# A change to a kernel

A Trainium2 kernel in raw Bass. Each change is traced through the code before it is run; then its result is given, and at the end why.

## The inputs

The reference program's inputs, by name, type and shape:

~~~text
L0_attn_hidden_states: float32 [4, 256, 512]
L0_attn_w_q_down: float32 [512, 192]
L0_attn_w_q_up_nope: float32 [192, 4096]
L0_attn_w_q_up_rope: float32 [192, 2048]
L0_attn_w_kv_down: float32 [512, 64]
L0_attn_w_k_rope: float32 [512, 64]
L0_attn_w_uk: float32 [4096, 64]
L0_attn_w_uv: float32 [4096, 64]
L0_attn_w_out: float32 [4096, 512]
L0_ffn_qweight_gu: uint32 [64, 2752]
L0_ffn_qzeros_gu: uint32 [4, 344]
L0_ffn_scales_gu: float32 [4, 2752]
L0_ffn_g_idx_gu: int32 [512]
L0_ffn_qweight_down: uint32 [172, 512]
L0_ffn_qzeros_down: uint32 [10, 64]
L0_ffn_scales_down: float32 [10, 512]
L0_ffn_g_idx_down: int32 [1376]
L1_attn_w_q: float32 [512, 4096]
L1_attn_w_k: float32 [512, 1024]
L1_attn_w_v: float32 [512, 1024]
L1_attn_w_o: float32 [4096, 512]
L1_attn_w_lq: float32 [512, 128]
L1_attn_w_lk: float32 [128, 4096]
L1_attn_w_lv: float32 [512, 4096]
L1_attn_w_lo: float32 [4096, 512]
L1_ffn_w1: float32 [1376, 512]
L1_ffn_w2: float32 [1376, 512]
L1_ffn_w3: float32 [512, 1376]
~~~

## The kernel

This version passes the check below. Parts that the changes do not touch are left out, as marked.

~~~python
from contextlib import ExitStack
import numpy as np
import concourse.bass as bass
from concourse import mybir
F32 = mybir.dt.float32
R32 = mybir.dt.float32r
U32 = mybir.dt.uint32
I32 = mybir.dt.int32
ALU = mybir.AluOpType
ACT = mybir.ActivationFunctionType
AX_XY = mybir.AxisListType.XY
P = 128
BATCH, SEQ, D = 4, 256, 512
TOK = BATCH * SEQ
TT = TOK // P
KT = D // P
HALF = 512
GROUPS, PER = 8, 4
# ... lines 19 to 22 left out
FT = 11
EPS = 1e-5
# ... lines 25 to 34 left out
def wait(eng, sem, value):
    if isinstance(value, int) and value <= 0:
        return
    eng.wait_ge(sem, value)
def hold(eng, passed, *waits):
    for sem, value in waits:
        wait(eng, sem, value)
    if any(not isinstance(value, int) for _, value in waits):
        eng.sem_inc(passed, 1)
# ... lines 44 to 48 left out
class Pair:
    def __init__(self, ctx, nc, name, shape):
        self.hi = ctx.enter_context(nc.sbuf_tensor(name + "_hi", shape, R32))
# ... lines 52 to 144 stand in the diff
        raw = ctx.enter_context(nc.sbuf_tensor("lq_raw", [P, KT, P], F32))
        W = Pair(ctx, nc, "lq_w", [P, KT, P])
        landed, w_hi, w_ready = sem("landed"), sem("w_hi"), sem("w_ready")
        multiplied, hi_done, lo_done = sem("multiplied"), sem("hi_done"), sem("lo_done")
        block = ctx.enter_context(nc.Block())
        @block.sync
        def _(sp):
            sp.dma_start(raw[:, :, :], w_lq.rearrange("(k p) m -> p k m", p=P)).then_inc(landed, 16)
        @block.vector
        def _(dve):
            dve.wait_ge(landed, 16)
            dve.tensor_copy(W.hi[:, :, :], raw[:, :, :]).then_inc(w_hi, 1)
            dve.wait_ge(w_hi, 1)
            dve.tensor_tensor(W.lo[:, :, :], raw[:, :, :], W.hi[:, :, :].bitcast(F32), ALU.subtract)\
               .then_inc(w_ready, 1)
            for h in range(2):
                dve.wait_ge(hi_done, h + 1)
                at = slice(h * HALF, (h + 1) * HALF)
                dve.tensor_tensor(LQ.lo[:, at], banks[h][:, :], LQ.hi[:, at].bitcast(F32), ALU.subtract)\
                   .then_inc(lo_done, 1)
        @block.scalar
        def _(act):
            for h in range(2):
                act.wait_ge(multiplied, h + 1)
                act.activation(LQ.hi[:, h * HALF:(h + 1) * HALF], banks[h][:, :], ACT.Copy)\
                   .then_inc(hi_done, 1)
        @block.tensor
        def _(pe):
            pe.wait_ge(w_ready, 1)
            for h in range(2):
                for k in range(KT):
                    last = product(pe, banks[h][:, :], W[:, k, :], XT[:, k, h * HALF:(h + 1) * HALF],
                                   k == 0, k == KT - 1)
                last.then_inc(multiplied, 1)
def latent_block(nc, XT, CQ, KC, CV, banks, w_down, cos_d, sin_d):
    N = QL + LAT + ROPE
    with ExitStack() as ctx:
        sb = lambda n, s, d: ctx.enter_context(nc.sbuf_tensor("l_" + n, s, d))
        sem = lambda n: ctx.enter_context(nc.semaphore("l_" + n))
# ... lines 184 to 186 left out
        W = Pair(ctx, nc, "l_w", [P, KT, N])
        landed, w_hi, w_ready = sem("landed"), sem("w_hi"), sem("w_ready")
        multiplied, hi_done, lo_done = sem("multiplied"), sem("hi_done"), sem("lo_done")
# ... lines 190 to 192 left out
        block = ctx.enter_context(nc.Block())
        @block.sync
        def _(sp):
            for d, s in ((raw[:, :, :], w_down.rearrange("(k p) m -> p k m", p=P)), (cos[:, :], cos_d),
                         (sin[:, :], sin_d)):
                sp.dma_start(d, s).then_inc(landed, 16)
        @block.vector
        def _(dve):
# ... lines 201 to 218 left out
            for u, (_, h, rows) in enumerate(units):
                dve.wait_ge(hi_done, u + 1)
                at = slice(h * HALF, (h + 1) * HALF)
                hi, lo = (dst[u // 2]((c, k), at) for c, k in ((CQ.hi, KC.hi), (CQ.lo, KC.lo)))
                src = banks[u][0:rows, :] if u < 4 else straight[:, h, :]
                dve.tensor_tensor(lo, src, hi.bitcast(F32), ALU.subtract)
            dve.wait_ge(hi_done, 7)
# ... lines 226 to 231 left out
        def _(act):
            for u, (_, h, rows) in enumerate(units):
                at = slice(h * HALF, (h + 1) * HALF)
                hi = dst[u // 2]((CQ.hi, KC.hi), at)
                if u < 4:
                    act.wait_ge(multiplied, u + 1)
                else:
                    act.wait_ge(rotated, h + 1)
                act.activation(hi, banks[u][0:rows, :] if u < 4 else straight[:, h, :], ACT.Copy)\
                   .then_inc(hi_done, 1)
            act.wait_ge(multiplied, 7)
            act.activation(CV.hi[:, :, LAT:2 * LAT], banks[6][:, :].rearrange("p (t r) -> p t r", t=TT), ACT.Copy)\
               .then_inc(hi_done, 1)
        @block.tensor
        def _(pe):
            pe.wait_ge(w_ready, 1)
            for u, (at, h, rows) in enumerate(units):
                for k in range(KT):
                    last = product(pe, banks[u][0:rows, :], W[:, k, at:at + rows],
                                   XT[:, k, h * HALF:(h + 1) * HALF], k == 0, k == KT - 1)
                last.then_inc(multiplied, 1)
            for t in range(TT):
                for k in range(KT):
                    last = product(pe, banks[6][:, t * LAT:(t + 1) * LAT], XT[:, k, t * P:(t + 1) * P],
                                   W[:, k, QL:QL + LAT], k == 0, k == KT - 1)
            last.then_inc(multiplied, 1)
L0_GROUPS, PAIRS = 4, 4
# ... lines 259 to 269 left out
def l0_step_units(n, last):
# ... lines 271 to 273 left out
    if n < PAIRS:
# ... lines 275 to 277 left out
    return out
def l0_units(first, last):
    out = [("W", i, 0) for i in range(PAIRS)] + [("A", 0), ("A", 1)] if first else []
# ... lines 281 to 287 stand in the diff
        sem = lambda n: ctx.enter_context(nc.semaphore("a0_" + n))
        pair = lambda n, s: Pair(ctx, nc, "a0_" + n, s)
        raw = sb("raw", [P, 2, 768], F32)
        WN = pair("wn", [P, 2, NP, QL + LAT])
        QW = pair("qw", [P, PAIRS, NP, 2, P])
        WOUT = pair("wout", [P, 2, NP, D])
        WUV = pair("wuv", [P, 2, 3, LAT])
        BH = pair("bh", [P, PAIRS, D])
# ... lines 296 to 299 left out
        mask = sb("mask", [P, P], F32)
        mask_r, ident_r = sb("mask_r", [P, P], R32), sb("ident_r", [P, P], R32)
        straight, crossed = sb("straight", [P, 2, HALF], F32), sb("crossed", [P, 2, HALF], F32)
        probs = sb("probs", [P, 2, NP * 3 * P], F32)
# ... lines 304 to 307 left out
        tables, tables_round, blank = sem("tables"), sem("tables_round"), sem("blank")
# ... lines 309 to 315 left out
        shared, scaled, turned = sem("shared"), sem("scaled"), sem("turned")
        pt_hi, pt_lo, applied, ot_hi, ot_lo = (sem("pt_hi"), sem("pt_lo"), sem("applied"), sem("ot_hi"),
                                               sem("ot_lo"))
        outputted, out_free = sem("outputted"), sem("out_free")
# ... lines 320 to 330 left out
            odd = 0 if first else n0
            names = lists(first, last)
            return {x: base + i for i, x in enumerate(names)}, {x: odd + i for i, x in enumerate(names)}
# ... lines 334 to 340 stand in the diff
            i = name[1]
            if name[0] == "W":
# ... lines 343 to 345 left out
        block = ctx.enter_context(nc.Block())
        @block.sync
        def _(sp):
            sp.dma_start(cos[:, :], cos_d).then_inc(tables, 16)
            sp.dma_start(sin[:, :], sin_d).then_inc(tables, 16)
            sp.dma_start(mask[:, :], mask_d).then_inc(tables, 16)
            def body(g, first, last):
                at, place = span("pieces", first, last, g)
                for _, name in l0_pieces(first, last):
                    kind, i, h, ahead = name
                    slot = place[name] % 2
                    wait(sp, split, at[name] - 1)
                    if kind == "NR":
                        src = w_nr[bass.ds(PAIRS * (g + ahead) + i, 1)]
                    else:
                        src = w_ou[bass.ds(NP * PAIRS * (g + ahead) + NP * i + h, 1)]
                    n = src.shape[-1]
                    sp.dma_start(raw[:, slot, 0:n], src.rearrange("a p n -> (a p) n")).then_inc(landed[slot], 16)
            groups(sp, body)
        @block.gpsimd
        def _(pool):
            def body(g, first, last):
# ... lines 368 to 370 left out
                def split_piece(name):
# ... lines 372 to 385 left out
                    for c, (cell, col, n) in enumerate(cells):
# ... lines 387 to 390 left out
                        pool.tensor_scalar(hi, src, 1.0, 1.0, ALU.mult, ALU.mult).then_inc(split_hi, 1)
                    for c, (cell, col, n) in enumerate(cells):
                        hi, lo = cell((WN.hi, QW.hi, WOUT.hi, WUV.hi)), cell((WN.lo, QW.lo, WOUT.lo, WUV.lo))
# ... lines 394 to 431 left out
        def _(act):
            def body(g, first, last):
                roped, roped_place = span("roped", first, last, g)
                number, place = span("units", first, last, g)
                def rope_high(name):
                    src = straight[:, roped_place[name] % 2, :].rearrange("p (a s) -> p a s", a=NP)
                    act.wait_ge(rope_sum, roped[name] + 1)
                    act.activation(Q.hi[:, name[1] % 2, :, :], src, ACT.Copy).then_inc(rope_hi, 1)
# ... lines 440 to 458 left out
                def probs_high(n, a):
                    act.wait_ge(turned, NP * (L0_STEPS * g + n) + a + 1)
                    if a == 0:
                        wait(act, applied, L0_STEPS * g + n)
                    act.activation(PT.hi[:, 3 * a * P:3 * (a + 1) * P], TURN[:, 0:3 * P], ACT.Copy).then_inc(pt_hi, 1)
                def out_high(n):
                    act.wait_ge(applied, L0_STEPS * g + n + 1)
                    wait(act, outputted, L0_STEPS * g + n - 1)
                    act.activation(OT.hi[:, n % 2, :], AV[:, 0:SEQ], ACT.Copy).then_inc(ot_hi, 1)
                if first:
                    for name in l0_units(True, False)[0:PAIRS + 2]:
# ... lines 470 to 480 left out
                        unit_high(name)
                if last:
# ... lines 483 to 489 stand in the diff
        def _(pe):
            pe.wait_ge(tables_round, 2)
            def body(g, first, last):
# ... lines 493 to 546 left out
                def turn(n, a):
# ... lines 548 to 552 left out
                    last_.then_inc(turned, 1)
# ... lines 554 to 606 left out
        def _(dve):
            dve.memset(crossed[0:LAT, :, :], 0.0)
            dve.memset(WUV.hi[:, :, 1, :].bitcast(F32), 0.0)
            dve.memset(WUV.lo[:, :, 1, :].bitcast(F32), 0.0).then_inc(blank, 1)
            dve.wait_ge(tables, 48)
            dve.tensor_copy(mask_r[:, :], mask[:, :]).then_inc(tables_round, 1)
            dve.tensor_copy(ident_r[:, :], ident[:, :]).then_inc(tables_round, 1)
            def body(g, first, last):
# ... lines 615 to 617 left out
                def rotate(name):
# ... lines 619 to 626 left out
                    dve.tensor_tensor(two(crossed[mid:P, slot, :]), two(bank[LAT:mid, :]), wide(sin[LAT:mid, :]),
                                      ALU.mult).then_inc(rope_crossed, 1)
# ... lines 629 to 644 left out
                def shares(n):
                    dve.wait_ge(exped, NC * (L0_STEPS * g + n + 1))
                    dve.reciprocal(share[:, n % 2, :], total[:, n % 2, :]).then_inc(shared, 1)
                def probs_low(n, a):
                    at = slice(3 * a * P, 3 * (a + 1) * P)
                    dve.wait_ge(pt_hi, NP * (L0_STEPS * g + n) + a + 1)
                    dve.tensor_tensor(PT.lo[:, at], TURN[:, 0:3 * P], PT.hi[:, at].bitcast(F32), ALU.subtract)\
                       .then_inc(pt_lo, 1)
# ... lines 653 to 656 left out
                def add_output(n):
                    b = n % L0_STEPS // PAIRS
                    dve.wait_ge(outputted, L0_STEPS * g + n + 1)
                    for t in range(2):
                        dve.tensor_tensor(X[:, 2 * b + t, :], OUT[t][:, :], X[:, 2 * b + t, :], ALU.add)\
                           .then_inc(out_free, 1)
                if first:
                    for name in l0_units(True, False)[0:PAIRS + 2]:
                        rotate(name) if name[0] == "A" else plain_low(name)
                for n in range(L0_STEPS):
                    units = l0_step_units(n, last)
                    peaks(n)
                    for name in units:
# ... lines 670 to 696 stand in the diff
             (3, ("WO", 2, 1)), (4, ("WO", 3, 0)), (4, ("WO", 3, 1))]
L1_AHEAD = [(11, ("QL", 0)), (12, ("VK", 0)), (12, ("VK", 1)), (13, ("VK", 2)), (13, ("VK", 3)), (14, ("QL", 1)),
# ... lines 699 to 726 left out
def code_on_act():
    out = []
    for i, step in enumerate(CODE_STEP):
        mates = [x for x, other in enumerate(CODE_STEP) if other == step]
# ... lines 731 to 737 stand in the diff
        sb = lambda n, s, d: ctx.enter_context(nc.sbuf_tensor("a1_" + n, s, d))
        sem = lambda n: ctx.enter_context(nc.semaphore("a1_" + n))
# ... lines 740 to 743 left out
        WO = pair("wo", [P, PER, 2, D])
        QK = pair("qk", [P, 6, SEQ])
        VL = pair("vl", [P, 2, 2, VLW])
# ... lines 747 to 757 stand in the diff
        nf_acc, nf_term = sb("nf_acc", [P, 2, LARGEST], F32), sb("nf_term", [P, CODE_RING, LARGEST], F32)
        nf_top, nf_safe, nf_inv = sb("nf_top", [P, 2, 9], F32), sb("nf_safe", [P, 9], F32), sb("nf_inv", [P, 9], F32)
# ... lines 760 to 763 left out
        tables, tables_round = sem("tables"), sem("tables_round")
# ... lines 765 to 771 left out
        shared, scaled, turned = sem("shared"), sem("scaled"), sem("turned")
        pt_hi, pt_lo, applied, ot_hi, ot_lo = (sem("pt_hi"), sem("pt_lo"), sem("applied"), sem("ot_hi"),
                                               sem("ot_lo"))
        outputted, out_free = sem("outputted"), sem("out_free")
# ... lines 776 to 789 left out
            names = lists(first, last)
            return {x: base + i for i, x in enumerate(names)}, {x: odd + i for i, x in enumerate(names)}
# ... lines 792 to 798 stand in the diff
            return b % 2 == 0
        def query_slot(n):
            return 4 + n % 2
        def key_slots(n):
            b, late = n // PER, n % 2
            if keys_first(b):
                return slice(0, 3, 2) if late else slice(0, 2)
            return slice(2, 4) if late else slice(1, 4, 2)
# ... lines 807 to 810 left out
        def rope_width(name):
            return HALF if name[0] == "A" else SEQ
# ... lines 813 to 824 left out
        block = ctx.enter_context(nc.Block())
        @block.sync
# ... lines 827 to 833 stand in the diff
                def load(name):
                    kind, i, ahead = name[0], name[1], name[-1]
                    slot = place[name] % 2
                    wait(sp, split, at[name] - 1)
                    if kind == "WO":
                        src = w_o[bass.ds(PER * g + i, 1), :, name[2] * D:(name[2] + 1) * D]
                    else:
                        src = (w_ql if kind == "QL" else w_vk)[bass.ds(PER * (g + ahead) + i, 1)]
                    n = src.shape[-1]
                    sp.dma_start(raw[:, slot, 0:n], src.rearrange("a p n -> (a p) n")).then_inc(landed[slot], 16)
                def code_load(q):
                    col, n = code_cols(q % PER)
                    hold(sp, passed["sp"], (nf_unit_done, PER * g + q))
                    sp.dma_start(nf_raw[:, 0:n], w_nf[bass.ds(g + q // PER, 1), :, col:col + n]
# ... lines 848 to 863 left out
                if first:
                    col, n = code_cols(0)
                    sp.dma_start(nf_raw[:, 0:n], w_nf[0, :, col:col + n]).then_inc(nf_landed, 16)
# ... lines 867 to 873 left out
            for stored in nf_stored:
                sp.wait_ge(stored, 16 * HEADS // 2)
        @block.gpsimd
        def _(pool):
            def body(g, first, last):
# ... lines 879 to 881 left out
                def split_piece(name):
# ... lines 883 to 886 left out
                    W = {"QL": WQL, "VK": WVK, "WO": WO}[kind]
                    hi, lo = cell(W.hi), cell(W.lo)
# ... lines 889 to 896 left out
                    pool.tensor_scalar(hi, src, 1.0, 1.0, ALU.mult, ALU.mult).then_inc(split_hi, 1)
# ... lines 898 to 939 left out
        def _(act):
            def body(g, first, last):
                roped, roped_place = span("roped", first, last, g)
                number, place = span("units", first, last, g)
                def rope_high(name):
# ... lines 945 to 948 left out
                    act.activation(rope_cell(name, QK.hi), src, ACT.Copy).then_inc(rope_hi, 1)
# ... lines 950 to 967 left out
                def probs_high(n, a):
                    act.wait_ge(turned, NP * (STEPS * g + n) + a + 1)
                    if a == 0:
                        wait(act, applied, STEPS * g + n)
                    act.activation(PT.hi[:, 3 * a * P:3 * (a + 1) * P], TURN[:, 0:3 * P], ACT.Copy).then_inc(pt_hi, 1)
# ... lines 973 to 992 left out
                if first:
                    act.wait_ge(tables, 64)
# ... lines 995 to 1007 left out
                        unit_high(name)
                if last:
# ... lines 1010 to 1016 stand in the diff
        def _(pe):
            pe.wait_ge(tables_round, 2)
            def body(g, first, last):
# ... lines 1020 to 1022 left out
                def piece_ready(kind, i, ahead=0, part=()):
                    name = (kind, i, *part, ahead)
# ... lines 1025 to 1072 left out
                def turn(n, a):
# ... lines 1074 to 1078 left out
                    last_.then_inc(turned, 1)
# ... lines 1080 to 1095 left out
                def output(n):
                    b, j = divmod(n % STEPS, PER)
                    pe.wait_ge(ot_lo, STEPS * g + n + 1)
                    if j == 0:
                        wait(pe, out_free, 2 * (BATCH * g + n // PER))
# ... lines 1101 to 1133 left out
                    output(STEPS - 1)
            groups(pe, body)
# ... lines 1136 to 1142 stand in the diff
                roped, roped_place = span("roped", first, last, g)
                plain, _ = span("plain", first, last, g)
                def rotate(name):
# ... lines 1146 to 1152 left out
                    dve.tensor_tensor(two(row), two(bank[:, 0:n]), cos[:, 0:s, :], ALU.mult)
                    wait(dve, rope_sum, r)
                    dve.tensor_tensor(two(crossed[0:64, 0:n]), two(bank[64:P, 0:n]), sin[64:P, 0:s, :], ALU.mult)
# ... lines 1156 to 1158 left out
                    dve.tensor_tensor(row, row, crossed[:, 0:n], ALU.add).then_inc(rope_sum, 1)
                def plain_low(name):
                    dve.wait_ge(v_hi, plain[name] + 1)
                    dve.tensor_tensor(plain_cell(name, VL.lo), ring[place[name] % 2][:, 0:VLW // 2],
                                      plain_cell(name, VL.hi).bitcast(F32), ALU.subtract).then_inc(ring_free, 1)
# ... lines 1164 to 1172 left out
                def shares(n):
                    dve.wait_ge(exped, NC * (STEPS * g + n + 1))
                    dve.reciprocal(share[:, n % 2, :], total[:, n % 2, :]).then_inc(shared, 1)
                def probs_low(n, a):
                    at = slice(3 * a * P, 3 * (a + 1) * P)
                    dve.wait_ge(pt_hi, NP * (STEPS * g + n) + a + 1)
                    dve.tensor_tensor(PT.lo[:, at], TURN[:, 0:3 * P], PT.hi[:, at].bitcast(F32), ALU.subtract)\
                       .then_inc(pt_lo, 1)
                def out_low(n):
                    dve.wait_ge(ot_hi, STEPS * g + n + 1)
                    dve.tensor_tensor(OT.lo[:, n % 2, :, :], AV[:, :].rearrange("p (a s) -> p a s", a=NP),
                                      OT.hi[:, n % 2, :, :].bitcast(F32), ALU.subtract).then_inc(ot_lo, 1)
                def add_output(n):
                    b = n % STEPS // PER
                    dve.wait_ge(outputted, STEPS * g + n + 1)
                    for t in range(2):
                        dve.tensor_tensor(X[:, 2 * b + t, :], OUT[t][:, :], X[:, 2 * b + t, :], ALU.add)\
                           .then_inc(out_free, 1)
# ... lines 1191 to 1197 left out
                def code_start(q):
# ... lines 1199 to 1208 left out
                    dve.scalar_tensor_tensor(out=nf_safe[:, 0:m], in0=top, scalar=0.0, in1=top, op0=ALU.is_equal,
                                             op1=ALU.add).then_inc(nf_measured, 1)
                    dve.wait_ge(nf_measured, 3 * piece + 2)
                    dve.reciprocal(nf_inv[:, 0:m], nf_safe[:, 0:m]).then_inc(nf_measured, 1)
                    dve.wait_ge(nf_measured, 3 * piece + 3)
                    dve.tensor_tensor(cut(nf_unit), cut(nf_raw), nf_inv[:, 0:m].unsqueeze(2).to_broadcast([P, m, BLK]),
                                      ALU.mult).then_inc(nf_unit_done, 1)
                    dve.wait_ge(nf_unit_done, piece + 1)
                def codes(n):
# ... lines 1218 to 1221 left out
                    for i, step in enumerate(CODE_STEP):
# ... lines 1223 to 1229 left out
                        dve.tensor_scalar(nf_term[:, i % CODE_RING, 0:w], nf_unit[:, 0:w], -BOUNDS[k], JUMPS[k],
                                          ALU.is_ge, ALU.mult).then_inc(nf_terms, 1)
                if first:
                    for name in l1_units(True, False)[0:5]:
                        unit_low(name)
                for n in range(STEPS):
# ... lines 1236 to 1245 stand in the diff
                    if not (first and n < 1):
# ... lines 1247 to 1269 stand in the diff
        W = Pair(ctx, nc, tag + "w", [P, 2, 3, 512])
        H = Pair(ctx, nc, tag + "h", [P, 2, HALF])
        act_gate = sb("act_gate", [P, 2, HALF], F32)
        hidden = sb("hidden", [P, 2, HALF], F32)
# ... lines 1274 to 1276 left out
        h_hi, h_lo, downed, added = sem("h_hi"), sem("h_lo"), sem("downed"), sem("added")
        HT = TT // 2
        UNITS = 2 * FT
        block = ctx.enter_context(nc.Block())
        def cells(u, i):
            m, s = u % FT, u % 2
            if i < 2:
                src = WGU[:, :, i * FT * P + m * P:i * FT * P + (m + 1) * P]
                hi, lo = (x[:, s, i, :].rearrange("p (k f) -> p k f", k=KT) for x in (W.hi, W.lo))
            else:
                src, hi, lo = WD[:, m, :], W.hi[:, s, i, :], W.lo[:, s, i, :]
            return src, hi, lo
        @block.gpsimd
        def _(pool):
            def split_low(u, i):
                if u >= UNITS:
                    return
                src, hi, lo = cells(u, i)
                pool.wait_ge(part_hi[i], u + 1)
                pool.tensor_tensor(lo, src, hi.bitcast(F32), ALU.subtract).then_inc(part_lo[i], 1)
            for u, i in ((0, 0), (0, 1), (1, 0), (1, 1), (0, 2)):
                split_low(u, i)
            for u in range(UNITS):
                split_low(u + 2, 0)
                split_low(u + 2, 1)
                split_low(u + 1, 2)
        @block.scalar
        def _(act):
            def split_high(u, i):
                if u >= UNITS:
                    return
                src, hi, _ = cells(u, i)
                wait(act, (gated, upped, downed)[i], u - 1)
                act.activation(hi, src, ACT.Copy).then_inc(part_hi[i], 1)
            for u, i in ((0, 0), (0, 1), (1, 0), (1, 1), (0, 2)):
                split_high(u, i)
            for u in range(UNITS):
                act.wait_ge(gated, u + 1)
                wait(act, product_done, u - 1)
                act.activation(act_gate[:, u % 2, :], banks[2 * (u % 2)][:, :], ACT.Silu).then_inc(silued, 1)
                split_high(u + 2, 0)
                act.wait_ge(product_done, u + 1)
                wait(act, downed, u - 1)
# ... lines 1320 to 1332 stand in the diff
                dve.wait_ge(downed, FT * (h + 1))
                for t in range(HT):
                    at = h * HT + t
                    dve.tensor_tensor(X[:, at, :], banks[4 + t][:, :], X[:, at, :], ALU.add).then_inc(added, 1)
            for u in range(UNITS):
# ... lines 1338 to 1340 left out
                dve.tensor_tensor(hidden[:, u % 2, :], banks[2 * (u % 2) + 1][:, :], act_gate[:, u % 2, :], ALU.mult)\
                   .then_inc(product_done, 1)
                dve.wait_ge(h_hi, u + 1)
                dve.tensor_tensor(H.lo[:, u % 2, :], hidden[:, u % 2, :], H.hi[:, u % 2, :].bitcast(F32),
# ... lines 1345 to 1356 stand in the diff
            def down(u):
                m, h = u % FT, u // FT
                pe.wait_ge(part_lo[2], u + 1)
                pe.wait_ge(h_lo, u + 1)
                if m == 0:
                    wait(pe, added, HT * h)
                for t in range(HT):
                    last = product(pe, banks[4 + t][:, :], H[:, u % 2, t * P:(t + 1) * P], W[:, u % 2, 2, :],
                                   m == 0, m == FT - 1)
                last.then_inc(downed, 1)
            for u in range(UNITS):
                at = slice(u // FT * HALF, (u // FT + 1) * HALF)
# ... lines 1369 to 1378 left out
def gptq_block(nc, ident, banks, WGU, WD, q):
    G1, G2 = q["s_gu"].shape[0], q["s_d"].shape[0]
    C = FT * P
    with ExitStack() as ctx:
        sb = lambda n, s, d: ctx.enter_context(nc.sbuf_tensor("q_" + n, s, d))
        sem = lambda n: ctx.enter_context(nc.semaphore("q_" + n))
# ... lines 1385 to 1394 left out
        parked = WD[0:G1, :, :].rearrange("g t d -> g (t d)")
# ... lines 1396 to 1405 left out
        block = ctx.enter_context(nc.Block())
        @block.sync
        def _(sp):
            for dst, src in ((packed[:, :], q["q_gu"]), (odd_shift[:, :], q["odd_shift"]),
                             (packed_d[:, :, :], q["q_d"]), (gi1[:, :], q["g_gu"].partition_broadcast(G1)),
                             (gi2, q["g_d"].partition_broadcast(G2)), (number[:, :], q["number"]),
                             (qz1[:, :, :], q["z_gu"]), (qz2[:, :], q["z_d"]), (s1, q["s_gu"]),
                             (s2[:, :], q["s_d"]), (tail_shift[:, :], q["shift_d"])):
                sp.dma_start(dst, src).then_inc(landed, 16)
# ... lines 1415 to 1466 left out
        def _(pe):
            pe.wait_ge(ready, 1)
            for i, (k, c) in enumerate(pieces):
                wait(pe, dequantised, i - 1)
                if k is None:
                    hot, at, n, Z, S = hot2[:, c * P:(c + 1) * P], slice(0, D), D, Z2, S2
                else:
                    first, n = chunks[c]
                    hot, at, Z, S = hot1[:, k * P:(k + 1) * P], slice(first, first + n), Z1, S1
                pe.matmul(banks[2 * (i % 2)][:, 0:n], hot, Z[:, at], start=True, stop=True)
                pe.matmul(banks[2 * (i % 2) + 1][:, 0:n], hot, S.hi[:, at], start=True, stop=False)
                pe.matmul(banks[2 * (i % 2) + 1][:, 0:n], hot, S.lo[:, at], start=False, stop=True)\
                  .then_inc(spread, 1)
def nf4_block(nc, ident, banks, WGU, WD, coded_w):
    with ExitStack() as ctx:
        sb = lambda n, s, d: ctx.enter_context(nc.sbuf_tensor("n_" + n, s, d))
        sem = lambda n: ctx.enter_context(nc.semaphore("n_" + n))
        codes = sb("codes", [P, GROUPS * CODE_COLS], F32)
        landed = [sem(f"landed{g}") for g in range(GROUPS)]
        turned, stored, zeroed = sem("turned"), sem("stored"), sem("zeroed")
        T3 = -(-INTER // P)
        F12 = 2 * T3
        block = ctx.enter_context(nc.Block())
# ... lines 1490 to 1494 left out
        def _(sp):
            for g in range(GROUPS):
                sp.dma_start(codes[:, g * CODE_COLS:(g + 1) * CODE_COLS], coded_w[g]).then_inc(landed[g], 16)
        @block.vector
        def _(dve):
            dve.memset(WGU[:, :, :].rearrange("p k (i f) -> p k i f", i=2)[:, :, :, INTER:FT * P], 0.0)
            dve.memset(WD[:, T3 - 1:FT, :], 0.0).then_inc(zeroed, 1)
        @block.tensor
        def _(pe):
            seen = [0]
            for n in range(F12):
                arrived(pe, (n + 1) * D, seen)
                wait(pe, stored, n - 1)
                tile = codes[:, n * D:(n + 1) * D]
                for k in range(KT):
                    last = pe.transpose(banks[n % 2][:, k * P:(k + 1) * P], tile[:, k:D:KT], ident[:, :])
                last.then_inc(turned, 1)
            arrived(pe, GROUPS * CODE_COLS, seen)
            for m in range(T3):
                n = F12 + m
                rows = min(P, INTER - m * P)
                wait(pe, stored, n - 1)
                for a in range(2):
                    for odd in range(2):
                        at = F12 * D + (2 * a + odd) * INTER + m * P
                        c = (2 * a + odd) * P
                        last = pe.transpose(banks[n % 2][0:rows, c:c + P], codes[:, at:at + rows], ident[:, :])
                last.then_inc(turned, 1)
        @block.scalar
        def _(act):
            for n in range(F12):
                m, i = divmod(n, 2)
                rows = min(P, INTER - m * P)
                act.wait_ge(turned, n + 1)
                at = i * FT * P + m * P
                act.activation(WGU[:, :, at:at + rows],
                               banks[n % 2][:, :].rearrange("p (k f) -> p k f", k=KT)[:, :, 0:rows], ACT.Copy)\
                   .then_inc(stored, 1)
            for m in range(T3):
                n = F12 + m
                rows = min(P, INTER - m * P)
                act.wait_ge(turned, n + 1)
                if m == T3 - 1:
                    act.wait_ge(zeroed, 1)
                act.activation(WD[0:rows, m, :].rearrange("f (a p o) -> f a o p", a=2, o=2),
                               banks[n % 2][0:rows, :].rearrange("f (a o p) -> f a o p", a=2, o=2), ACT.Copy)                   .then_inc(stored, 1)
def kernel_program(nc, x, out, w):
    with ExitStack() as ctx:
        X = ctx.enter_context(nc.sbuf_tensor("X", [P, TT, D], F32))
        ident = ctx.enter_context(nc.sbuf_tensor("ident", [P, P], F32))
        banks = [ctx.enter_context(nc.psum_tensor(f"bank{i}", [P, 512], F32)) for i in range(8)]
# ... lines 1546 to 1585 stand in the diff
    a = {}
    c = np.ascontiguousarray
# ... lines 1588 to 1590 left out
    a["x"] = inputs["L0_attn_hidden_states"].reshape(TOK, D)
    tiles = lambda m, n: c(m[order].reshape(KT, P, n, -1).transpose(2, 1, 0, 3)).reshape(n, P, -1)
    a["w_lq"] = inputs["L1_attn_w_lq"][order]
    lk = inputs["L1_attn_w_lk"].reshape(P, HEADS, HD).transpose(1, 0, 2)
    a["l1_ql"] = c(np.concatenate([tiles(inputs["L1_attn_w_q"], HEADS), lk], axis=2))
    both_kv = np.concatenate([inputs["L1_attn_w_" + n][order].reshape(KT, P, GROUPS, -1) for n in ("k", "v", "lv")], axis=3)
    a["l1_vk"] = c(both_kv.transpose(2, 0, 1, 3)).reshape(GROUPS * KT, P, -1)
    a["l1_o"] = c(np.concatenate([inputs["L1_attn_w_o"].reshape(HEADS, P, D),
# ... lines 1599 to 1674 left out
~~~

## The check

Each version is built for the chip and then run in the instruction-level simulator with its race detector on. The run must end, and the outputs must be finite and agree with the reference within bounds. A version can fail by a data race, a semaphore race, a deadlock, NaN or inf, wrong values, a read of memory that it has not written, or a refusal by the build. The simulator fills memory that was never written with NaN and refuses most reads of bytes that still belong to an earlier tile. The race detector takes semaphore waits and drains, with what follows from them, as order. Queue order serves between TensorE's matmuls and transposes, except in the row-tile case below; on another engine it does not order a compute instruction's write after an earlier compute instruction's read, whatever the distance. It also counts as data races, when nothing orders them, two engines on one PSUM bank and 32-partition quadrant, reads included; two matmuls from different row tiles of one tiling mode into one bank and quadrant; and two Pool instructions in which different Q7 cores both read or both write the same 16 partitions, the cores being counted from each operand's start partition. A wait on an engine's compute instruction covers its earlier compute instructions. Most reads of SBUF or PSUM bytes last written under another tensor's name are refused, padding included.

## Change 1, to the kernel above

~~~diff
--- before.py
+++ after.py
@@ -52,93 +52,62 @@
         self.lo = ctx.enter_context(nc.sbuf_tensor(name + "_lo", shape, R32))
     def __getitem__(self, key):
         return self.hi[key], self.lo[key]
-def norm_buffers(ctx, nc):
-    sizes = (("stats", [P, TT, 6]), ("moments", [P, TT, 2]), ("root", [P, TT]), ("inverse", [P, TT]))
-    signals = ("stats_done", "moments_done", "var_ready", "root_ready", "inverse_done", "x_ready")
-    return {**{n: ctx.enter_context(nc.sbuf_tensor("ln_" + n, s, F32)) for n, s in sizes},
-            **{n: ctx.enter_context(nc.semaphore("ln_" + n)) for n in signals}}
-def measure(dve, X, norm, normed, tiles):
-    for t in tiles:
-        dve.bn_stats(norm["stats"][:, t, :], X[:, t, :]).then_inc(norm["stats_done"], 1)
-    for t in tiles:
-        dve.wait_ge(norm["stats_done"], TT * normed + t + 1)
-        dve.bn_aggr(norm["moments"][:, t, :], norm["stats"][:, t, :]).then_inc(norm["moments_done"], 1)
-def variance(dve, norm, normed, tiles):
-    at = slice(tiles[0], tiles[-1] + 1)
-    dve.wait_ge(norm["moments_done"], TT * normed + tiles[-1] + 1)
-    dve.tensor_scalar(norm["root"][:, at], norm["moments"][:, at, 1], EPS, None, ALU.add)\
-       .then_inc(norm["var_ready"], 1)
-def deviation(act, norm, normed, part, tiles):
-    at = slice(tiles[0], tiles[-1] + 1)
-    act.wait_ge(norm["var_ready"], 2 * normed + part + 1)
-    act.activation(norm["moments"][:, at, 1], norm["root"][:, at], ACT.Sqrt).then_inc(norm["root_ready"], 1)
-def normalise(dve, X, norm, normed, part, tiles):
-    at = slice(tiles[0], tiles[-1] + 1)
-    dve.wait_ge(norm["root_ready"], 2 * normed + part + 1)
-    dve.reciprocal(norm["inverse"][:, at], norm["moments"][:, at, 1]).then_inc(norm["inverse_done"], 1)
-    dve.wait_ge(norm["inverse_done"], 2 * normed + part + 1)
-    for t in tiles:
-        dve.tensor_scalar(X[:, t, :], X[:, t, :], norm["moments"][:, t, 0:1], norm["inverse"][:, t:t + 1],
-                          ALU.subtract, ALU.mult).then_inc(norm["x_ready"], 1)
-def transposed_block(nc, X, XT, ident, banks, signals, norm, normed, flipped, early):
+def transposed_block(nc, tag, X, XT, ident, banks, signals, normed, flipped):
     with ExitStack() as ctx:
-        turned, hi_done, lo_done = signals
-        late = range(early, TT)
+        sb = lambda n, s, d: ctx.enter_context(nc.sbuf_tensor(tag + n, s, d))
+        stats = sb("stats", [P, TT, 6], F32)
+        moments = sb("moments", [P, TT, 2], F32)
+        root = sb("root", [P, TT], F32)
+        inverse = sb("inverse", [P, TT], F32)
+        stats_done, moments_done, var_ready, root_ready, inverse_done, x_ready, turned, hi_done, lo_done = signals
+        normalise = normed is not None
         block = ctx.enter_context(nc.Block())
         def bank_view(t):
-            return banks[t % 4][:, :].rearrange("p (k c) -> p k c", k=KT)
+            return banks[t % 2][:, :].rearrange("p (k c) -> p k c", k=KT)
         @block.vector
         def _(dve):
-            def low(t):
-                dve.wait_ge(hi_done, TT * flipped + t + 1)
-                dve.tensor_tensor(XT.lo[:, :, t * P:(t + 1) * P], bank_view(t),
-                                  XT.hi[:, :, t * P:(t + 1) * P].bitcast(F32),
-                                  ALU.subtract).then_inc(lo_done, 1)
-            if normed is not None:
-                measure(dve, X, norm, normed, late)
-                variance(dve, norm, normed, late)
-                low(0)
-                normalise(dve, X, norm, normed, 1, late)
-            for t in range(0 if normed is None else 1, TT):
-                low(t)
+            if normalise:
+                for t in range(TT):
+                    dve.bn_stats(stats[:, t, :], X[:, t, :]).then_inc(stats_done, 1)
+                for t in range(TT):
+                    dve.wait_ge(stats_done, TT * normed + t + 1)
+                    dve.bn_aggr(moments[:, t, :], stats[:, t, :]).then_inc(moments_done, 1)
+                dve.wait_ge(moments_done, TT * (normed + 1))
+                dve.tensor_scalar(root[:, :], moments[:, :, 1], EPS, None, ALU.add).then_inc(var_ready, 1)
+                dve.wait_ge(root_ready, normed + 1)
+                dve.reciprocal(inverse[:, :], moments[:, :, 1]).then_inc(inverse_done, 1)
+                dve.wait_ge(inverse_done, normed + 1)
+                for t in range(TT):
+                    dve.tensor_scalar(X[:, t, :], X[:, t, :], moments[:, t, 0:1], inverse[:, t:t + 1],
+                                      ALU.subtract, ALU.mult).then_inc(x_ready, 1)
+            if XT is not None:
+                for t in range(TT):
+                    dve.wait_ge(hi_done, TT * flipped + t + 1)
+                    dve.tensor_tensor(XT.lo[:, :, t * P:(t + 1) * P], bank_view(t),
+                                      XT.hi[:, :, t * P:(t + 1) * P].bitcast(F32),
+                                      ALU.subtract).then_inc(lo_done, 1)
         @block.scalar
         def _(act):
-            def high(t):
-                act.wait_ge(turned, TT * flipped + t + 1)
-                act.activation(XT.hi[:, :, t * P:(t + 1) * P], bank_view(t), ACT.Copy)\
-                   .then_inc(hi_done, 1)
-            high(0)
-            if normed is not None:
-                deviation(act, norm, normed, 1, late)
-            for t in range(1, TT):
-                high(t)
+            if normalise:
+                act.wait_ge(var_ready, normed + 1)
+                act.activation(moments[:, :, 1], root[:, :], ACT.Sqrt).then_inc(root_ready, 1)
+            if XT is not None:
+                for t in range(TT):
+                    act.wait_ge(turned, TT * flipped + t + 1)
+                    act.activation(XT.hi[:, :, t * P:(t + 1) * P], bank_view(t), ACT.Copy)\
+                       .then_inc(hi_done, 1)
         @block.tensor
         def _(pe):
+            if XT is None:
+                return
             for t in range(TT):
-                if normed is not None:
-                    pe.wait_ge(norm["x_ready"], TT * normed + t + 1)
-                if t >= 4:
-                    pe.wait_ge(lo_done, TT * flipped + t - 3)
+                if normalise:
+                    pe.wait_ge(x_ready, TT * normed + t + 1)
+                if t >= 2:
+                    pe.wait_ge(lo_done, TT * flipped + t - 1)
                 for k in range(KT):
-                    last = pe.transpose(banks[t % 4][:, k * P:(k + 1) * P], X[:, t, k:D:KT], ident[:, :])
+                    last = pe.transpose(banks[t % 2][:, k * P:(k + 1) * P], X[:, t, k:D:KT], ident[:, :])
                 last.then_inc(turned, 1)
-def last_block(nc, X, out, norm, normed, stored):
-    late = range(TT // 2, TT)
-    with nc.Block() as block:
-        @block.vector
-        def _(dve):
-            measure(dve, X, norm, normed, late)
-            variance(dve, norm, normed, late)
-            normalise(dve, X, norm, normed, 1, late)
-        @block.scalar
-        def _(act):
-            deviation(act, norm, normed, 1, late)
-        @block.sync
-        def _(sp):
-            for t in late:
-                sp.wait_ge(norm["x_ready"], TT * normed + t + 1)
-                sp.dma_start(out[t * P:(t + 1) * P, :], X[:, t, :]).then_inc(stored, 16)
-            sp.wait_ge(stored, 16 * (1 + len(late)))
 def latent_query_block(nc, XT, LQ, banks, w_lq):
     with ExitStack() as ctx:
         sem = lambda n: ctx.enter_context(nc.semaphore("lq_" + n))
@@ -281,7 +250,7 @@
     for n in range(L0_STEPS):
         out += l0_step_units(n, last)
     return out
-def l0_attention_block(nc, X, CQ, KC, CV, norm, normed, ident, banks, w_nr, w_ou, cos_d, sin_d, mask_d):
+def l0_attention_block(nc, X, CQ, KC, CV, ident, banks, w_nr, w_ou, cos_d, sin_d, mask_d):
     NP = 2
     with ExitStack() as ctx:
         sb = lambda n, s, d: ctx.enter_context(nc.sbuf_tensor("a0_" + n, s, d))
@@ -334,7 +303,7 @@
         assert len(l0_pieces(False, False)) % 2 == 0 and len(l0_units(False, False)) % 2 == 0
         def groups(eng, body):
             body(0, True, False)
-            for g in range(1, L0_GROUPS - 1):
+            with eng.Fori(1, L0_GROUPS - 1) as g:
                 body(g, False, False)
             body(L0_GROUPS - 1, False, True)
         def plain_cells(name, bank, x):
@@ -483,7 +452,6 @@
                     out_high(L0_STEPS - 2)
                     for a in range(NP):
                         probs_high(L0_STEPS - 1, a)
-                    deviation(act, norm, normed, 0, range(TT - 2))
                     out_high(L0_STEPS - 1)
             groups(act, body)
         @block.tensor
@@ -670,27 +638,21 @@
                         if name[0] == "A":
                             rotate(name)
                     shares(n)
+                    if not (first and n < 1):
+                        probs_low(n - 1, 0)
                     if not (first and n < 2):
                         out_low(n - 2)
-                    if not (first and n < 1):
-                        probs_low(n - 1, 0)
                         probs_low(n - 1, 1)
                     if n % PAIRS == 2 and not (first and n < 3):
                         add_output(n - 3)
-                        if last and n > PAIRS:
-                            tiles = range(2 * (n // PAIRS) - 2, 2 * (n // PAIRS))
-                            dve.wait_ge(out_free, 2 * (BATCH * g + n // PAIRS))
-                            measure(dve, X, norm, normed, tiles)
                     for name in units:
                         if name[0] != "A":
                             plain_low(name)
                 if last:
-                    variance(dve, norm, normed, range(TT - 2))
                     out_low(L0_STEPS - 2)
                     for a in range(NP):
                         probs_low(L0_STEPS - 1, a)
                     out_low(L0_STEPS - 1)
-                    normalise(dve, X, norm, normed, 0, range(TT - 2))
                     add_output(L0_STEPS - 1)
             groups(dve, body)
 L1_PIECES = [(1, ("WO", 0, 0)), (1, ("WO", 0, 1)), (2, ("WO", 1, 0)), (2, ("WO", 1, 1)), (3, ("WO", 2, 0)),
@@ -731,7 +693,7 @@
         out.append(mates.index(i) >= (len(mates) + 1) // 2)
     return out
 CODE_ACT = code_on_act()
-def l1_attention_block(nc, X, XT, LQ, norm, normed, ident, banks, w_ql, w_vk, w_o, cos_d, sin_d, mask_d, w_nf, nf_edges, coded_w):
+def l1_attention_block(nc, X, XT, LQ, ident, banks, w_ql, w_vk, w_o, cos_d, sin_d, mask_d, w_nf, nf_edges, coded_w):
     NP = 2
     VLW = (PER + 1) * HD
     with ExitStack() as ctx:
@@ -747,11 +709,11 @@
         PT = pair("pt", [P, NP * 3 * P])
         OT = pair("ot", [P, 2, NP, SEQ])
         cos, sin = sb("cos", [P, 2, SEQ], F32), sb("sin", [P, 2, SEQ], F32)
+        mask = sb("mask", [P, P], F32)
         mask_r, ident_r = sb("mask_r", [P, P], R32), sb("ident_r", [P, P], R32)
         straight = sb("straight", [P, 2, HALF], F32)
         crossed = sb("crossed", [P, HALF], F32)
         probs = sb("probs", [P, 2, NP * 3 * P], F32)
-        mask = probs[:, 0, 0:P]
         dip, total, share = sb("dip", [P, 2, 4], F32), sb("total", [P, 2, 4], F32), sb("share", [P, 2, 4], F32)
         LARGEST = CODE_AT[4] - CODE_AT[3]
         nf_raw, nf_unit = sb("nf_raw", [P, LARGEST], F32), sb("nf_unit", [P, LARGEST], F32)
@@ -792,7 +754,7 @@
         assert len(l1_pieces(False, False)) % 2 == 0 and len(l1_units(False, False)) % 2 == 0
         def groups(eng, body):
             body(0, True, False)
-            for g in range(1, GROUPS - 1):
+            with eng.Fori(1, GROUPS - 1) as g:
                 body(g, False, False)
             body(GROUPS - 1, False, True)
         def keys_first(b):
@@ -827,7 +789,7 @@
         def _(sp):
             sp.dma_start(cos[:, :, :], cos_d).then_inc(tables, 16)
             sp.dma_start(sin[:, :, :], sin_d).then_inc(tables, 16)
-            sp.dma_start(mask, mask_d).then_inc(tables, 16)
+            sp.dma_start(mask[:, :], mask_d).then_inc(tables, 16)
             sp.dma_start(edges[:, :], nf_edges).then_inc(tables, 16)
             def body(g, first, last):
                 at, place = span("pieces", first, last, g)
@@ -1010,7 +972,6 @@
                     out_high(STEPS - 2)
                     for a in range(NP):
                         probs_high(STEPS - 1, a)
-                    deviation(act, norm, normed, 0, range(TT - 2))
                     out_high(STEPS - 1)
             groups(act, body)
         @block.tensor
@@ -1136,7 +1097,7 @@
         @block.vector
         def _(dve):
             dve.wait_ge(tables, 64)
-            dve.tensor_copy(mask_r[:, :], mask).then_inc(tables_round, 1)
+            dve.tensor_copy(mask_r[:, :], mask[:, :]).then_inc(tables_round, 1)
             dve.tensor_copy(ident_r[:, :], ident[:, :]).then_inc(tables_round, 1)
             def body(g, first, last):
                 number, place = span("units", first, last, g)
@@ -1236,10 +1197,10 @@
                     peaks(n)
                     codes(n)
                     shares(n)
+                    if not (first and n < 1):
+                        probs_low(n - 1, 0)
                     if not (first and n < 2):
                         out_low(n - 2)
-                    if not (first and n < 1):
-                        probs_low(n - 1, 0)
                     units = l1_step_units(n, last)
                     for name in units[0:1]:
                         unit_low(name)
@@ -1247,23 +1208,17 @@
                         probs_low(n - 1, 1)
                     if n % PER == 2 and not (first and n < 3):
                         add_output(n - 3)
-                        if last and n > PER:
-                            tiles = range(2 * (n // PER) - 2, 2 * (n // PER))
-                            dve.wait_ge(out_free, 2 * (BATCH * g + n // PER))
-                            measure(dve, X, norm, normed, tiles)
                     for name in units[1:]:
                         unit_low(name)
                 if last:
-                    variance(dve, norm, normed, range(TT - 2))
                     out_low(STEPS - 2)
                     for a in range(NP):
                         probs_low(STEPS - 1, a)
                     out_low(STEPS - 1)
                     code_end(PER - 1)
-                    normalise(dve, X, norm, normed, 0, range(TT - 2))
                     add_output(STEPS - 1)
             groups(dve, body)
-def ffn_block(nc, tag, X, XT, banks, WGU, WD, norm, normed, out, stored):
+def ffn_block(nc, tag, X, XT, banks, WGU, WD):
     with ExitStack() as ctx:
         sb = lambda n, s, d: ctx.enter_context(nc.sbuf_tensor(tag + n, s, d))
         sem = lambda n: ctx.enter_context(nc.semaphore(tag + n))
@@ -1320,13 +1275,6 @@
                 act.activation(H.hi[:, u % 2, :], hidden[:, u % 2, :], ACT.Copy).then_inc(h_hi, 1)
                 split_high(u + 2, 1)
                 split_high(u + 1, 2)
-                if u == FT + 1:
-                    deviation(act, norm, normed, 0, range(HT))
-        if out is not None:
-            @block.sync
-            def _(sp):
-                sp.wait_ge(norm["x_ready"], TT * normed + HT)
-                sp.dma_start(out[0:HALF, :].rearrange("(t p) d -> p t d", p=P), X[:, 0:HT, :]).then_inc(stored, 16)
         @block.vector
         def _(dve):
             def add(h):
@@ -1345,12 +1293,6 @@
                                   ALU.subtract).then_inc(h_lo, 1)
                 if u == FT:
                     add(0)
-                    dve.wait_ge(added, HT)
-                    measure(dve, X, norm, normed, range(HT))
-                if u == FT + 1:
-                    variance(dve, norm, normed, range(HT))
-                if u == FT + 3:
-                    normalise(dve, X, norm, normed, 0, range(HT))
             add(1)
         @block.tensor
         def _(pe):
@@ -1546,40 +1488,46 @@
         started, stored = ctx.enter_context(nc.semaphore("started")), ctx.enter_context(nc.semaphore("stored"))
         XT = Pair(ctx, nc, "XT", [P, KT, TOK])
         coded_w = nc.dram_tensor("coded_w", (GROUPS, P, CODE_COLS), F32, kind="Internal").ap()
-        signals = [ctx.enter_context(nc.semaphore("t_" + n)) for n in ("turned", "hi_done", "lo_done")]
-        norm = norm_buffers(ctx, nc)
+        signals = [ctx.enter_context(nc.semaphore("t_" + n)) for n in
+                   ("stats_done", "moments_done", "var_ready", "root_ready", "inverse_done", "x_ready", "turned",
+                    "hi_done", "lo_done")]
         with nc.Block() as block:
             @block.sync
             def _(sp):
                 sp.dma_start(X[:, :, :], x.rearrange("(t p) d -> p t d", p=P)).then_inc(started, 16)
                 sp.dma_start(ident[:, :], w["ident"]).then_inc(started, 16)
                 sp.wait_ge(started, 32)
-        transposed_block(nc, X, XT, ident, banks, signals, norm, None, 0, TT)
+        transposed_block(nc, "t0_", X, XT, ident, banks, signals, None, 0)
         with ExitStack() as scope:
             CQ, KC = Pair(scope, nc, "CQ", [P, 2, TOK]), Pair(scope, nc, "KC", [P, TOK])
             CV = Pair(scope, nc, "CV", [P, TT, 3 * LAT])
             latent_block(nc, XT, CQ, KC, CV, banks, w["w_down"], w["l0_cos"], w["l0_sin"])
-            l0_attention_block(nc, X, CQ, KC, CV, norm, 0, ident, banks, w["l0_nr"], w["l0_ou"], w["l0_qcos"], w["l0_qsin"],
+            l0_attention_block(nc, X, CQ, KC, CV, ident, banks, w["l0_nr"], w["l0_ou"], w["l0_qcos"], w["l0_qsin"],
                                w["mask"])
         with ExitStack() as scope:
             WGU = scope.enter_context(nc.sbuf_tensor("WGU0", [P, KT, 2 * FT * P], F32))
             WD = scope.enter_context(nc.sbuf_tensor("WD0", [P, FT, D], F32))
             gptq_block(nc, ident, banks, WGU, WD, w)
-            transposed_block(nc, X, XT, ident, banks, signals, norm, 0, 1, TT - 2)
-            ffn_block(nc, "f0_", X, XT, banks, WGU, WD, norm, 1, None, None)
-        transposed_block(nc, X, XT, ident, banks, signals, norm, 1, 2, TT // 2)
+            transposed_block(nc, "t1_", X, XT, ident, banks, signals, 0, 1)
+            ffn_block(nc, "f0_", X, XT, banks, WGU, WD)
+        transposed_block(nc, "t2_", X, XT, ident, banks, signals, 1, 2)
         with ExitStack() as scope:
             LQ = Pair(scope, nc, "LQ", [P, TOK])
             latent_query_block(nc, XT, LQ, banks, w["w_lq"])
-            l1_attention_block(nc, X, XT, LQ, norm, 2, ident, banks, w["l1_ql"], w["l1_vk"], w["l1_o"], w["l1_cos"],
+            l1_attention_block(nc, X, XT, LQ, ident, banks, w["l1_ql"], w["l1_vk"], w["l1_o"], w["l1_cos"],
                                w["l1_sin"], w["mask"], w["w_nf"], w["nf_edges"], coded_w)
         with ExitStack() as scope:
             WGU = scope.enter_context(nc.sbuf_tensor("WGU1", [P, KT, 2 * FT * P], F32))
             WD = scope.enter_context(nc.sbuf_tensor("WD1", [P, FT, D], F32))
             nf4_block(nc, ident, banks, WGU, WD, coded_w)
-            transposed_block(nc, X, XT, ident, banks, signals, norm, 2, 3, TT - 2)
-            ffn_block(nc, "f1_", X, XT, banks, WGU, WD, norm, 3, out, stored)
-        last_block(nc, X, out, norm, 3, stored)
+            transposed_block(nc, "t3_", X, XT, ident, banks, signals, 2, 3)
+            ffn_block(nc, "f1_", X, XT, banks, WGU, WD)
+        transposed_block(nc, "t4_", X, None, ident, banks, signals, 3, None)
+        with nc.Block() as block:
+            @block.sync
+            def _(sp):
+                sp.dma_start(out.rearrange("(t p) d -> p t d", p=P), X[:, :, :]).then_inc(stored, 16)
+                sp.wait_ge(stored, 16)
 def width_order():
     return np.arange(D).reshape(P, KT).T.reshape(-1)
 def laid_out(inputs):
~~~

### Trace

1. The diff, in order.
 - `norm_buffers`, `measure`, `variance`, `deviation`, `normalise` and `last_block` go. `transposed_block` allocates its own `stats`, `moments`, `root`, `inverse`, takes nine semaphores, and uses two banks instead of four.
 - `l0_attention_block`: signature loses `norm, normed`; `groups` uses `eng.Fori(1, L0_GROUPS - 1)`; `deviation` goes from Scalar.
 - L0 Vector loop: `probs_low(n - 1, 0)` moves before `out_low(n - 2)`; the measuring calls go.
 - L1: `mask` becomes its own SBUF tensor, `groups` uses `Fori`, `deviation` goes, `probs_low(n - 1, 0)` moves, measuring goes.
 - `ffn_block`: norm work and the early store go.
 - `kernel_program`: new signals, new calls, a closing `t4_` block, one final store.

2. Bank rotation in `transposed_block`. With `banks[t % 2]`, PE at t=2 waits `lo_done >= TT*flipped + 1`, the increment of t=0, the last reader of bank 0. `low` of t=0 itself waited `hi_done` of t=0, so Scalar's read is covered too. At t=7 the wait is `TT*flipped + 6`, which is t=5, on bank 1. For `flipped` 0, 1, 2, 3 the base is 0, 8, 16, 24, and each block adds exactly 8 to `turned`, `hi_done` and `lo_done`. The rotation closes.

3. Normalisation chain. Eight `bn_stats` raise `stats_done` from 8·normed; `bn_aggr` of t waits `8*normed + t + 1`. `tensor_scalar` into `root` waits `moments_done >= 8*(normed+1)`. Scalar waits `var_ready >= normed + 1`, then writes `moments[:, :, 1]`; Vector's read of that column is covered by `var_ready`. `reciprocal` waits `root_ready`, and the scaling waits `inverse_done`. Is the in-place write of X ordered after `bn_stats` read it? The `stats_done` waits cover every tile. `normed` runs 0, 1, 2, 3 at t1, t2, t3, t4, so the counts agree. The matching `x_ready` wait on PE is `8*normed + t + 1`.

4. The `t4_` block has `XT is None`: PE returns, Scalar does only the Sqrt, Vector skips the transposed part, so `TT * None` is never evaluated. The final DMA is in a later block, raises `stored` by 16 and is waited at 16. The removed early store in `ffn_block` was the only other user of `stored` in sight. This closes.

5. Space. Each `t*_` block takes 192 + 64 + 32 + 32 = 320 bytes per partition, what the removed norm buffers held throughout. The L1 block gains a 512-byte `mask` and loses those resident 320 bytes, so growth there is 192 bytes. Small. The new `mask` is written by its DMA, and `tables >= 64` is waited before `tensor_copy(mask_r[:, :], mask[:, :])`.

6. `Fori`. `wait` passes non-integer values to `wait_ge`, and `hold` raises `passed` when a value is not an integer, so the helpers already cater for a register-held g. `w_nr[bass.ds(...)]` and its fellows already index dynamically. The body of `span` is partly left out, so nothing further can be drawn from it. Group 0 and the final group remain ordinary calls.

7. L0 Vector loop, with its indentation. Before, the lines were:
 `if not (first and n < 2): out_low(n - 2)`, then `if not (first and n < 1):` holding both `probs_low(n - 1, 0)` and `probs_low(n - 1, 1)`.
 After, `if not (first and n < 1):` holds only `probs_low(n - 1, 0)`, and `if not (first and n < 2):` holds `out_low(n - 2)` followed by `probs_low(n - 1, 1)`, the unchanged context line. Does any trip lose a call?
 - first, n=0: neither guard opens. As before.
 - first, n=1: `probs_low(0, 0)` runs. The second guard is `not (True and True)`, false, so `probs_low(0, 1)` does not run.
 - first, n=2: `probs_low(1, 0)`, `out_low(0)`, `probs_low(1, 1)`.
 - a middle group, n=0: all three run.
 So one call, `probs_low(0, 1)` of group 0, is lost for good. No other line printed issues it; the `if last` tail issues only step `L0_STEPS - 1`.

8. What that call did. It waited `pt_hi >= 2`, wrote `PT.lo[:, 384:768]` and raised `pt_lo` to 2. Now `pt_lo` stays at 1 after trip n=1.
 Trip n=2 on Vector: after `peaks`, any rotations and `shares(2)`, comes `probs_low(1, 0)`, which waits `pt_hi >= 3`. That third increment is Scalar's `probs_high(1, 0)`, which after its wait on `turned` does `wait(act, applied, L0_STEPS * g + n)` = `applied >= 1`.
 `applied` reaches 1 when PE multiplies step 0's probabilities with the values. That product takes both halves of PT as hi and lo pairs, so it needs the second low half. Its wait lines are among those left out; the numbering `NP * (L0_STEPS * g + n) + a + 1` for `pt_hi` and `turned` implies `pt_lo >= 2` for step 0, a=1.
 PE then holds at `pt_lo` 1 of 2, Scalar holds at `applied` 0 of 1, Vector holds at `pt_hi` 2 of 3 (or earlier, should `peaks(2)` or `shares(2)` need later PE work). The only next `pt_lo` increment is behind Vector's own wait. The cycle is closed.

9. Could PE go on without that wait? Then it would read `PT.lo` columns 384 to 767, which nobody has written in group 0, and the failure would be an unwritten read. A pass is not available either way, since the low half of real probabilities has to be there.

10. L1 for comparison. There `probs_low(n - 1, 1)` stands after `for name in units[0:1]`, under its own `if not (first and n < 1):`, which the diff leaves alone. At n=1 both halves run. The order swap only brings `probs_low(n-1, 0)` ahead of `out_low(n-2)`; each writes its own buffer and has its own wait. No count is lost.

11. `add_output` in L0 keeps its guard, `n % PAIRS == 2`, and the removed `measure` took away only extra waits on `out_free` needed by its own reads of X. The FFN's removed calls likewise take their waits with them.

12. Weighing. The transposed blocks, the mask and the final store close. The lost `probs_low(0, 1)` is certain on every schedule and is met in group 0, ahead of the `Fori` trips and of every normalising block. The forecast is that PE, Scalar and Vector wait on each other in the first steps of the L0 attention; an unwritten read of `PT.lo` is the lesser alternative, resting on the unseen PE wait.

Verdict before the run: it deadlocks (chance of passing: 2 in 100).

### Result

The version deadlocked.

~~~text
DeadlockException: Deadlock detected!
simulate(): machine quiescent with 48 timeline(s) still parked — deadlock:
  core 0 I-1257: parked on SemWait { wait: SyncWait { sync_type: semaphore, id: 142, ant_name: Some("a0_applied"), wait_mode: sem_ge_imm, wait_value: Some(1), wait_reg: None }, receive_overhead_ns: 8 }
  core 0 I-2615: parked on SemWait { wait: SyncWait { sync_type: semaphore, id: 141, ant_name: Some("a0_pt_lo"), wait_mode: sem_ge_imm, wait_value: Some(2), wait_reg: None }, receive_overhead_ns: 29 }
  core 0 I-435: parked on SemWait { wait: SyncWait { sync_type: semaphore, id: 126, ant_name: Some("a0_split"), wait_mode: sem_ge_imm, wait_value: Some(13), wait_reg: None }, receive_overhead_ns: 0 }
  core 0 I-5880: parked on SemWait { wait: SyncWait { sync_type: semaphore, id: 140, ant_nam
~~~

## Trying a fix

Steps 7 and 8 found this: `a0_pt_lo` stays short of 2 without `probs_low(0, 1)`, leaving `a0_applied` short of 1. The `a0_split` 13 line is the loader, likely downstream; the message is cut. The call needs its `n < 1` guard back. L1 already has it.

~~~diff
--- before.py
+++ after.py
@@ -643,4 +643,5 @@
                     if not (first and n < 2):
                         out_low(n - 2)
+                    if not (first and n < 1):
                         probs_low(n - 1, 1)
                     if n % PAIRS == 2 and not (first and n < 3):
~~~

At n=1 of group 0 both halves are now issued, so `pt_lo` reaches 2 and `applied` can reach 1. Every other trip keeps its calls, and the new order of `probs_low(n - 1, 0)` before `out_low(n - 2)` stays. No buffer or semaphore is added. The risk is what the early deadlock hid: the `Fori` trips with left-out helpers, and the reordered reads in L0 and L1. The printed counts close, so a pass is likely. Chance of passing: 88 in 100.

The patched version passed the check.

The run confirms that the guard's return ends the deadlock and that the `Fori` trips and the reordered calls pass the check; the patched version was not run on a chip. The patch cures the fault: the low half and its increment come back, and no order beyond the call's own wait is added. It gives up no part of the change. That the `a0_split` wait is the loader's and lies downstream rests on the semaphore's name and on `wait(sp, split, at[name] - 1)`, with `span` partly left out.

## Why change 1 failed

A wait for at least a count can end only if the increments it counts are issued by work that does not itself wait on it. The rule comes from the code and the message. Before the change, one `if not (first and n < 1):` held both calls of `probs_low`, so each step raised `pt_lo` once for each half. A chip would be harmed too: the Trainium skill's page on debugging hangs lists an unsatisfiable set of semaphore waits as a cause of hangs (not run).

The trace in hindsight. Steps 7 and 8 decided it, and they hold. The message prints the values awaited and not the values reached. Step 4 is false where it says the early store "was the only other user of `stored` in sight": the removed `last_block` also raised `stored` and waited on `16 * (1 + len(late))`. That does not change its finding, as both are gone. Step 8 inferred the left-out wait on `pt_lo`; the message shows that wait, and so closes step 9's alternative of an unwritten read. Step 6 left the `Fori` trips open because the body of `span` is partly left out; the pass of the patched version bears them out.

To carry over. When a call is moved out of a shared `if`, read which guard its unchanged neighbours now fall under, and run the first trips to confirm that every call still issues its semaphore increment once.
